# A change to a kernel

A Trainium2 kernel in Tile for eight cores. Each change is traced through the code before it is run; then its result is given, and at the end why.

## The inputs

From the reference program:

~~~python
kernel_name = 'mk_cond_resid_d2_seqx_r4_6ac598'
_drawn_inputs = setup_float32
def setup_float32(seed: int=0):
    np.random.seed(seed)
    _w = jnp.asarray
    def _rec_inputs():
        import jax
        import jax.numpy as jnp
        _rk = jax.random.key(0)
        x = 7.22e-05 + 1 * jax.random.normal(jax.random.fold_in(_rk, 1), (16, 256, 512), jnp.float32)
        _lenS = 256 - jax.random.randint(jax.random.fold_in(_rk, 7), (16,), 0, max(1, 256 // 4) + 1, jnp.int32)
        _lenS2 = 256 - jax.random.randint(jax.random.fold_in(_rk, 8), (16,), 0, max(1, 256 // 4) + 1, jnp.int32)
        cond_2048 = jax.random.bernoulli(jax.random.fold_in(_rk, 11), 0.5063, (16, 512)).astype(jnp.float32)
        return (x, cond_2048)
    x, cond_2048 = _rec_inputs()
    def _L0_cond_setup():
        import jax, jax.numpy as jnp
        import numpy as np
        NH = 8
        NEG = -1e+30
        key = jax.random.key(0)
        k1, k2, k3, k4 = jax.random.split(key, 4)
        B, D, T = (4, 256, 512)
        x = jax.random.normal(k1, (B, D, T), dtype=jnp.float32)
        mask = jax.random.randint(k2, (B, T), 0, 2).astype(jnp.float32)
        lim = float(np.sqrt(6.0 / (D + D)))
        Wq = jax.random.uniform(k3, (D, D), dtype=jnp.float32, minval=-lim, maxval=lim)
        Wo = jax.random.uniform(k4, (D, D), dtype=jnp.float32, minval=-lim, maxval=lim)
        return {'x': x, 'mask': mask, 'Wq': Wq, 'Wo': Wo}
    _L0_cond_all = _L0_cond_setup()
    _L0_cond_in = {k: v for k, v in _L0_cond_all.items() if k in ('Wq', 'Wo')}
    del _L0_cond_all
    def _L1_cond_setup():
        import jax, jax.numpy as jnp
        import numpy as np
        B, T, D = (16, 128, 512)
        key = jax.random.key(0)
        k0, k1, k2, k3 = jax.random.split(key, 4)
        scale = 1.0 / np.sqrt(D)
        return {'initial_state': jax.random.normal(k0, (B, D), jnp.float32), 'inputs': jax.random.normal(k1, (B, T, D), jnp.float32), 'W_ih': jax.random.normal(k2, (D, 3 * D), jnp.float32) * scale, 'W_hh': jax.random.normal(k3, (D, 3 * D), jnp.float32) * scale, 'b_ih': jnp.zeros((3 * D,), jnp.float32), 'b_hh': jnp.zeros((3 * D,), jnp.float32)}
    _L1_cond_all = _L1_cond_setup()
    _L1_cond_in = {k: v for k, v in _L1_cond_all.items() if k in ('W_ih', 'W_hh', 'b_ih', 'b_hh')}
    del _L1_cond_all
    return {'x': x, 'cond_2048': cond_2048, 'L0_cond_Wq': _L0_cond_in['Wq'], 'L0_cond_Wo': _L0_cond_in['Wo'], 'L1_cond_W_ih': _L1_cond_in['W_ih'], 'L1_cond_W_hh': _L1_cond_in['W_hh'], 'L1_cond_b_ih': _L1_cond_in['b_ih'], 'L1_cond_b_hh': _L1_cond_in['b_hh']}
def setup_float32(seed=0):
    import zlib
    import numpy as np
    out = dict(_drawn_inputs(seed))
    spreads = {'L1_cond_b_ih': (0.0, 0.1), 'L1_cond_b_hh': (0.0, 0.1)}
    factors = {}
    for name, (base, spread) in spreads.items():
        noise = np.random.default_rng([zlib.crc32(name.encode()), seed]).standard_normal(out[name].shape)
        drawn = base * np.exp(spread * noise) if base else spread * noise
        out[name] = jnp.asarray(drawn.astype(out[name].dtype))
    for name, factor in factors.items():
        out[name] = (out[name] * factor).astype(out[name].dtype)
    return out
def setup_inputs():
    return {k: jnp.asarray(v).astype(jnp.bfloat16) for k, v in setup_float32(0).items()}
~~~

## The kernel

This version passes the check below.

~~~python
import concourse.bass as bass
from concourse import mybir
BF = mybir.dt.bfloat16
F32 = mybir.dt.float32
I32 = mybir.dt.int32
AF = mybir.ActivationFunctionType
OP = mybir.AluOpType
AX = mybir.AxisListType
ET = mybir.EngineType
PSUM = bass.MemoryType.PSUM
L = 16
C = 16
N = 2 * C
J = 320
MID = J // 2
OFF = -500.0
SCALE = 32.0 ** -0.5
NEG = -1e30 / SCALE
SAFE = 1e26
TOL = 2.0 ** -5
GROUP = [list(range(8))]
GATES = {"r": 0, "z": 1, "n": 2}
ORDER = "raa naa rba rab nab rbb nbx zax zbx"
PIECES = ((0, 4), (4, 4), (8, 4), (12, 2), (14, 2))
def input_shard_spec():
    ax = ("core_a", "core_b", "hbm")
    return {"x": (ax, None, None), "cond_2048": (ax, None)}
class K:
    pass
def kernel(tc, ins, outs):
    nc = tc.nc
    s = K()
    s.tc, s.nc, s.out = tc, nc, outs[0]
    x, cond = ins["x"], ins["cond_2048"]
    Wq, Wo = ins["L0_cond_Wq"], ins["L0_cond_Wo"]
    Wih, Whh = ins["L1_cond_W_ih"], ins["L1_cond_W_hh"]
    bih, bhh = ins["L1_cond_b_ih"], ins["L1_cond_b_hh"]
    with tc.tile_pool(name="const", bufs=1) as cp, tc.tile_pool(name="gw", bufs=3) as s.gw, \
            tc.tile_pool(name="pp", bufs=1, space=PSUM) as s.pp:
        s.cp = cp
        s.xn = cp.tile([128, 2, 2, 512], BF, name="xn")
        s.wqn = cp.tile([128, 2, 256], BF, name="wqn")
        s.won = cp.tile([128, 2, 256], BF, name="won")
        s.maskb = cp.tile([128, 2, 512], BF, name="maskb")
        s.condr = cp.tile([2, 512], BF, name="condr")
        s.wih = cp.tile([128, 4, 1536], BF, name="wih")
        s.whh = cp.tile([128, 4, 1536], BF, name="whh")
        s.brow = cp.tile([2, 1536], BF, name="brow")
        s.ident = cp.tile([128, 128], BF, name="ident")
        s.tri = cp.tile([128, 128], BF, name="tri")
        s.ones = cp.tile([128, 512], BF, name="ones")
        s.onesc = cp.tile([128, 1], F32, name="onesc")
        s.flag = cp.tile([1, 4], I32, name="flag")
        s.fl = cp.tile([128, 8], BF, name="fl")
        s.warm = cp.tile([1, 2], F32, name="warm")
        nc.sync.dma_start(out=s.wqn[:], in_=Wq[:, :].rearrange("(k p) d -> p k d", p=128))
        nc.scalar.dma_start(out=s.xn[:, 0], in_=x[0].rearrange("(k p) t -> p k t", p=128))
        nc.sync.dma_start(out=s.condr[:], in_=cond[:, :])
        nc.sync.dma_start(out=s.xn[:, 1], in_=x[1].rearrange("(k p) t -> p k t", p=128))
        nc.sync.dma_start(out=s.maskb[:], in_=cond[:, :].unsqueeze(0).broadcast_to([128, 2, 512]))
        nc.sync.dma_start(out=s.won[:], in_=Wo[:, :].rearrange("(k p) d -> p k d", p=128))
        nc.sync.dma_start(out=s.brow[0:1, :], in_=bih[:].unsqueeze(0))
        nc.sync.dma_start(out=s.brow[1:2, :], in_=bhh[:].unsqueeze(0))
        nc.sync.dma_start(out=s.wih[:], in_=Wih[:, :].rearrange("(k p) d -> p k d", p=128))
        nc.sync.dma_start(out=s.whh[:], in_=Whh[:, :].rearrange("(k p) d -> p k d", p=128))
        nc.vector.memset(s.ones[:], 1.0)
        nc.vector.memset(s.warm[:], 0.0)
        nc.scalar.activation(s.warm[:, 1:2], s.warm[:, 0:1], AF.Exp)
        nc.gpsimd.memset(s.ident[:], 0.0)
        nc.gpsimd.affine_select(out=s.ident[:], in_=s.ident[:], compare_op=OP.not_equal, fill=1.0, base=0,
                                pattern=[[-1, 128]], channel_multiplier=1)
        nc.gpsimd.affine_select(out=s.tri[:], in_=s.ones[:, 0:128], compare_op=OP.is_ge, fill=0.0, base=0,
                                pattern=[[1, 128]], channel_multiplier=-1)
        s.x1T = cp.tile([128, 4, L, 2, C], BF, name="x1T")
        s.xc = s.x1T[:].rearrange("p k l b c -> p k (l b c)")
        s.gi = cp.tile([128, L, 12, N], BF, name="gi")
        s.wqT = cp.tile([128, 2, 256], BF, name="wqT")
        s.woT = cp.tile([128, 2, 256], BF, name="woT")
        s.V = cp.tile([128, 2, 4, 256], BF, name="V")
        s.bias = cp.tile([128, 12], F32, name="bias")
        s.bhn = cp.tile([128, 4, N], BF, name="bhn")
        s.mcol = cp.tile([128, 4, 2], BF, name="mcol")
        s.need = cp.tile([128, 1], F32, name="need")
        with tc.tile_pool(name="at", bufs=1) as s.ap, tc.tile_pool(name="aw", bufs=3) as s.aw, \
                tc.tile_pool(name="aps", bufs=3, space=PSUM) as s.sp:
            with tc.manual_schedule(engines={ET.PE, ET.DVE, ET.Activation}):
                attention(s)
        with tc.tile_pool(name="gt", bufs=1) as s.gp, tc.tile_pool(name="gps", bufs=1, space=PSUM) as s.gq:
            gru(s)
def count_flag(s, col, v):
    nc = s.nc
    ps = s.pp.tile([1, 1], F32, name="psf", tag="mm")
    nc.tensor.matmul(ps[:], v, s.onesc[:], start=True, stop=True)
    nc.vector.tensor_copy(s.flag[:, col:col + 1], ps[:])
    return lambda: nc.values_load(s.flag[0:1, col:col + 1], min_val=0, max_val=128)
def project(s, ps, l0, l1, ms, bs=(0, 2)):
    o = ps.rearrange("p m (l b c) -> p m l b c", b=2, c=C)[:, :, :, bs[0]:bs[1], :]
    for j, m in enumerate(ms):
        for k in range(4):
            s.nc.tensor.matmul(o[:, j], s.wih[:, k, m * 128:(m + 1) * 128], s.x1T[:, k, l0:l1, bs[0]:bs[1], :],
                               start=k == 0, stop=k == 3)
def place(s, eng, ps, l0, l1, ms):
    n = len(ms)
    if eng == "act":
        for j, m in enumerate(ms):
            s.nc.scalar.activation(s.gi[:, l0:l1, m, :], ps[:, j, :].rearrange("p (l n) -> p l n", n=N), AF.Identity,
                                   bias=s.bias[:, m:m + 1])
    else:
        s.nc.vector.tensor_tensor(s.gi[:, l0:l1, ms[0]:ms[0] + n, :].rearrange("p l m n -> p m l n"),
                                  ps.rearrange("p m (l n) -> p m l n", n=N),
                                  s.bias[:, ms[0]:ms[0] + n].unsqueeze(2).unsqueeze(3).broadcast_to([128, n, l1 - l0, N]),
                                  op=OP.add)
def out_proj(s, ps, ctxT, b, h, part):
    nc = s.nc
    for i in range(2):
        t = slice((2 * h + i) * 128, (2 * h + i + 1) * 128)
        if part != 1:
            for dk in range(2):
                nc.tensor.matmul(ps[:, i, dk * 128:(dk + 1) * 128], s.xn[:, b, dk, t], s.ident[:],
                                 start=i == 0 and dk == 0, stop=False)
            nc.tensor.matmul(ps[:, i, :], ctxT[:, 0, t], s.woT[:, 0, :], start=False, stop=False)
        if part != 0:
            nc.tensor.matmul(ps[:, i, :], ctxT[:, 1, t], s.woT[:, 1, :], start=False, stop=i == 1)
def put_x1T(s, ps, b, h, engs):
    for i in range(2):
        f = s.nc.scalar.copy if engs[i] == "act" else s.nc.vector.tensor_copy
        f(s.x1T[:, 2 * h + i, :, b, :], ps[:, i, :].rearrange("p (c l) -> p l c", l=L))
def attention(s):
    tc, nc, ap, aw, pp, sp, V = s.tc, s.nc, s.ap, s.aw, s.pp, s.sp, s.V
    vec, act, pool, pe = nc.vector, nc.scalar, nc.gpsimd, nc.tensor
    big = lambda: sp.tile([128, 2, 512], F32, name="s2")
    bank = lambda tag="mm": pp.tile([128, 512], F32, name="pu", tag=tag)
    copy = {"act": act.copy, "dve": vec.tensor_copy}
    jrow = ap.tile([128, 384], BF, name="jrow")
    jcol = ap.tile([128, 4], F32, name="jcol")
    mean = ap.tile([128, 1], BF, name="mean")
    Sel = ap.tile([128, 2, 4, 384], BF, name="Sel")
    SelT = [ap.tile([128, 3, 512], BF, name=f"SelT{b}") for b in range(2)]
    qc = [ap.tile([128, 2, J], BF, name=f"qc{b}") for b in range(2)]
    Vc = [ap.tile([128, 2, 8, 33], BF, name=f"Vc{b}") for b in range(2)]
    V3 = [ap.tile([128, 4, 2, 33], BF, name=f"V3{b}") for b in range(2)]
    ctx = [ap.tile([128, 3, 256], BF, name=f"ctx{b}") for b in range(2)]
    vm = [ap.tile([1, 256], BF, name=f"vm{b}") for b in range(2)]
    ctxT = [ap.tile([128, 2, 512], BF, name=f"ctxT{b}") for b in range(2)]
    rcs = ap.tile([128, 2, 4, 3, 2, 1], F32, name="rcs")
    pool.iota(jrow[:, 0:J], pattern=[[1, J]], base=-MID, channel_multiplier=0, allow_small_or_imprecise_dtypes=True)
    pool.iota(jrow[:, J:384], pattern=[[1, 384 - J]], base=256 - MID, channel_multiplier=0, allow_small_or_imprecise_dtypes=True)
    pool.iota(jcol[:, 0:2], pattern=[[128, 2]], base=-MID, channel_multiplier=1, allow_small_or_imprecise_dtypes=True)
    for h in range(2):
        r = slice(64 * h, 64 * h + 64)
        pool.iota(jcol[r, 3:4], pattern=[[0, 1]], base=256 - MID, channel_multiplier=1, allow_small_or_imprecise_dtypes=True)
    pool.iota(jcol[:, 2:3], pattern=[[0, 1]], base=J - 128 - MID, channel_multiplier=1, allow_small_or_imprecise_dtypes=True)
    pool.memset(jcol[0:64, 2:3], -1000.0)
    pool.memset(jcol[0:1, 2:3], OFF)
    pool.memset(mean[:], 1.0 / 512)
    pool.memset(s.onesc[:], 1.0)
    pool.memset(s.fl[:], 0.0)
    for b in range(2):
        pool.memset(V3[b][:], 0.0)
    wp = bank()
    def warm(n):
        for _ in range(n):
            pe.matmul(wp[:], s.ones[:, 0:128], s.ones[:], start=True, stop=True)
    def select(b):
        for k in range(4):
            vec.tensor_scalar(Sel[:, b, k, :], jrow[:], rcol[:, k, b:b + 1], None, op0=OP.is_equal)
    def turn(src, dst):
        pt = pp.tile([128, 2, 256], BF, name="pt", tag="mm")
        for dk in range(2):
            for ek in range(2):
                pe.transpose(pt[:, dk, ek * 128:(ek + 1) * 128], src[:, ek, dk * 128:(dk + 1) * 128], s.ident[:])
        act.copy(dst[:], pt[:])
    def values(b, engs):
        ps = big()
        for tb in range(4):
            for dk in range(2):
                pe.matmul(ps[:, tb // 2, 256 * (tb % 2):256 * (tb % 2) + 256], s.xn[:, b, dk, tb * 128:(tb + 1) * 128],
                          s.wqT[:, dk, :], start=dk == 0, stop=dk == 1)
        for i in range(2):
            copy[engs[i]](V[:, b, 2 * i:2 * i + 2, :], ps[:, i, :].rearrange("p (t e) -> p t e", t=2))
    def pack_q(b, engs):
        ps = big()
        for e in range(2):
            for k in range(4):
                pe.matmul(ps[:, e, 0:J], V[:, b, k, 128 * e:128 * e + 128], Sel[:, b, k, 0:J], start=k == 0, stop=k == 3)
            copy[engs[e]](qc[b][:, e, :], ps[:, e, 0:J])
    def pack_v(b, eng):
        ps = bank()
        for jt in range(2):
            for k in range(4):
                pe.matmul(ps[:, jt * 256:(jt + 1) * 256], Sel[:, b, k, jt * 128:(jt + 1) * 128], V[:, b, k],
                          start=k == 0, stop=k == 3)
        copy[eng](Vc[b][:, :, :, 0:32], ps[:].rearrange("p (t h d) -> p t h d", t=2, h=8))
    def pack_last(b, eng):
        ps = bank("pc")
        for k in range(4):
            pe.matmul(ps[:, 0:256], Sel[:, b, k, 256:384], V[:, b, k], start=k == 0, stop=k == 3)
        for k in range(4):
            pe.matmul(ps[0:1, 256:512], mean[:], V[:, b, k], start=k == 0, stop=k == 3)
        v = ps[:, 0:256].rearrange("p (g q d) -> p g q d", q=2, d=32)
        for q in range(2):
            copy[eng](V3[b][64 * q:64 * q + 64, :, q, 0:32], v[64 * q:64 * q + 64, :, q, :])
        copy[eng](vm[b][:], ps[0:1, 256:512])
    R = {}
    def ranks(b):
        r = R[b] = aw.tile([128, 512], BF, name="r")
        vec.tensor_tensor_scan(r[:], s.ones[:], s.maskb[:, b], -1.0 - MID, op0=OP.mult, op1=OP.add)
        last = r[:, 511:512]
        for t in range(2):
            vec.tensor_tensor(Vc[b][:, t, :, 32:33], jcol[:, t:t + 1].unsqueeze(2).broadcast_to([128, 8, 1]),
                              last.unsqueeze(2).broadcast_to([128, 8, 1]), op=OP.is_le)
        for q in range(2):
            h = slice(64 * q, 64 * q + 64)
            vec.tensor_tensor(V3[b][h, :, q, 32:33], jcol[h, 3:4].unsqueeze(2).broadcast_to([64, 4, 1]),
                              last[h].unsqueeze(2).broadcast_to([64, 4, 1]), op=OP.is_le)
    def spread(b):
        w = aw.tile([128, 512], BF, name="w")
        r2 = aw.tile([128, 512], BF, name="r2")
        pool.tensor_scalar(w[:], s.maskb[:, b], -2 * OFF, OFF, op0=OP.mult, op1=OP.add)
        vec.tensor_tensor(r2[:], R[b][:], w[:], op=OP.min)
        for jt in range(3):
            pool.tensor_scalar(SelT[b][:, jt, :], r2[:], jcol[:, jt:jt + 1], None, op0=OP.is_equal)
    P = {}
    def score(b, e, u):
        ps = big()
        if u == 0:
            for i in range(2):
                for q in range(2):
                    j = 32 * (2 * i + q)
                    pe.matmul(ps[64 * q:64 * q + 64, i, 0:J], qc[b][j:j + 32, e, 256:J], qc[b][j:j + 32, e, :],
                              start=True, stop=True, tile_position=(j, 64 * q))
        else:
            i, kt = (u - 1) // 2, (u - 1) % 2
            for q in range(2):
                j = 32 * (2 * i + q)
                pe.matmul(ps[:, q, 0:J], qc[b][j:j + 32, e, kt * 128:(kt + 1) * 128], qc[b][j:j + 32, e, :],
                          start=True, stop=True, tile_position=(j, 0))
        p = P[b, e, u] = aw.tile([128, 2, J], BF, name="P", bufs=10)
        act.activation(p[:], ps[:, :, 0:J], AF.Exp, scale=SCALE)
    starts = (0, 128, J - 128)
    def weigh(b, e, i):
        pc = pp.tile([128, 3, 2, 33], F32, name="pc")
        g = 2 * e + i
        for t, o in enumerate(starts):
            pe.matmul(pc[:, t], P[b, e, 0][:, i, o:o + 128], V3[b][:, g], start=True, stop=False)
            for kt in range(2):
                for q in range(2):
                    pe.matmul(pc[:, t, q, :], P[b, e, 1 + 2 * i + kt][:, q, o:o + 128], Vc[b][:, kt, 2 * g + q, :],
                              start=False, stop=kt == 1 and q == 1)
        rc = rcs[:, b, g]
        vec.reciprocal(rc, pc[:, :, :, 32:33])
        vec.tensor_tensor(ctx[b][:, :, 64 * g:64 * g + 64].rearrange("p t (q d) -> p t q d", q=2), pc[:, :, :, 0:32],
                          rc.broadcast_to([128, 3, 2, 32]), op=OP.mult)
        if i == 1:
            vec.tensor_copy(ctx[b][0:1, 2, 128 * e:128 * e + 128], vm[b][:, 128 * e:128 * e + 128])
    def unpack(b, e, eng):
        o = bank()
        for jt in range(3):
            pe.matmul(o[:], ctx[b][:, jt, e * 128:(e + 1) * 128], SelT[b][:, jt, :], start=jt == 0, stop=jt == 2)
        copy[eng](ctxT[b][:, e, :], o[:])
    def project_out(b, h, engs):
        o = bank()[:].rearrange("p (i d) -> p i d", i=2)
        out_proj(s, o, ctxT[b], b, h, 2)
        put_x1T(s, o, b, h, engs)
    def small():
        ps = pp.tile([128, 12, 2], F32, name="psb", tag="mm")
        for m in range(12):
            pe.matmul(ps[:, m, :], s.brow[:, m * 128:(m + 1) * 128], s.ones[0:2, 0:2] if m < 8 else s.ident[0:2, 0:2],
                      start=True, stop=True)
        vec.tensor_copy(s.bias[:], ps[:, :, 0])
        vec.tensor_copy(s.bhn[:], ps[:, 8:12, 1:2].broadcast_to([128, 4, N]))
    warm(6)
    ps = pp.tile([128, 2, 4, 2], F32, name="psm", tag="pc")
    for k in range(4):
        pe.matmul(ps[:, 0, k, :], s.condr[:, k * 128:(k + 1) * 128], s.ident[0:2, 0:2], start=True, stop=True)
    vec.tensor_copy(s.mcol[:], ps[:, 0])
    rcol = ap.tile([128, 4, 2], F32, name="rcol")
    wcol = ap.tile([128, 4, 2], F32, name="wcol")
    vec.tensor_scalar(wcol[:], s.mcol[:], -2 * OFF, OFF, op0=OP.mult, op1=OP.add)
    warm(1)
    turn(s.wqn, s.wqT)
    for k in range(4):
        pe.matmul(ps[:, 1, k, :], s.tri[:], s.mcol[:, k, :], start=True, stop=k == 0)
        for i in range(k):
            pe.matmul(ps[:, 1, k, :], s.ones[:, 0:128], s.mcol[:, i, :], start=False, stop=i == k - 1)
    vec.scalar_tensor_tensor(rcol[:], ps[:, 1], -1.0 - MID, wcol[:], op0=OP.add, op1=OP.min)
    cmax = ap.tile([128, 4], F32, name="cmax")
    select(0)
    values(0, ("act", "dve"))
    select(1)
    vec.tensor_reduce(cmax[:, 0:1], ps[:, 1], axis=AX.XY, op=OP.max)
    values(1, ("act", "act"))
    pack_q(0, ("act", "dve"))
    pack_v(0, "dve")
    score(0, 0, 0)
    score(0, 0, 1)
    pack_last(0, "dve")
    ranks(0)
    score(0, 0, 2)
    pack_q(1, ("dve", "dve"))
    score(0, 0, 3)
    spread(0)
    score(0, 0, 4)
    weigh(0, 0, 0)
    pack_v(1, "dve")
    score(0, 1, 0)
    score(0, 1, 1)
    weigh(0, 0, 1)
    pack_last(1, "dve")
    score(0, 1, 2)
    ranks(1)
    score(0, 1, 3)
    weigh(0, 1, 0)
    unpack(0, 0, "dve")
    score(0, 1, 4)
    score(1, 0, 0)
    score(1, 0, 1)
    spread(1)
    turn(s.won, s.woT)
    weigh(0, 1, 1)
    score(1, 0, 2)
    unpack(0, 1, "dve")
    score(1, 0, 3)
    project_out(0, 0, ("dve", "dve"))
    score(1, 0, 4)
    weigh(1, 0, 0)
    score(1, 1, 0)
    project_out(0, 1, ("dve", "dve"))
    score(1, 1, 1)
    weigh(1, 0, 1)
    score(1, 1, 2)
    small()
    score(1, 1, 3)
    unpack(1, 0, "dve")
    weigh(1, 1, 0)
    score(1, 1, 4)
    act.activation(s.warm[:, 1:2], P[1, 1, 4][0:1, 0, 0:1], AF.Sigmoid)
    X, Y = big(), big()
    gates = [(X[:, 0, :], range(0, 4)), (Y[:, 0, :], range(4, 8)), (X[:, 1, :], range(8, 12))]
    gates = [(p.rearrange("p (m n) -> p m n", m=4), ms) for p, ms in gates]
    for p, ms in gates:
        project(s, p, 0, 4, ms, (0, 1))
    weigh(1, 1, 1)
    Z = big()[:].rearrange("p h (i d) -> p h i d", i=2)
    for h in range(2):
        out_proj(s, Z[:, h], ctxT[1], 1, h, 0)
    unpack(1, 1, "dve")
    for h in range(2):
        out_proj(s, Z[:, h], ctxT[1], 1, h, 1)
        put_x1T(s, Z[:, h], 1, h, ("act", "dve"))
    for (p, ms), eng in zip(gates, ("dve", "act", "dve")):
        project(s, p, 0, 4, ms, (1, 2))
        place(s, eng, p, 0, 4, ms)
    m1 = ap.tile([128, 8], F32, name="m1")
    r1 = ap.tile([128, 48], F32, name="r1")
    mc = s.mcol[:].rearrange("p k b -> p (k b)")
    rv = rcs[:].rearrange("p b g t q o -> p (b g t q o)")
    vec.scalar_tensor_tensor(m1[:], mc, 1.0, mc, op0=OP.subtract, op1=OP.mult)
    vec.tensor_reduce(cmax[:, 1:2], m1[:], axis=AX.X, op=OP.max, apply_absolute_value=True)
    vec.tensor_scalar(cmax[:, 0:1], cmax[:, 0:1], J + 0.5, None, op0=OP.is_gt)
    vec.tensor_scalar(cmax[:, 1:2], cmax[:, 1:2], 0.0, None, op0=OP.is_gt)
    vec.tensor_scalar(r1[:], rv, 2.0, None, op0=OP.is_le)
    vec.scalar_tensor_tensor(r1[:], rv, 1.0 / SAFE, r1[:], op0=OP.is_ge, op1=OP.mult)
    vec.tensor_reduce(cmax[:, 2:3], r1[:], axis=AX.X, op=OP.min)
    vec.tensor_scalar(cmax[:, 2:3], cmax[:, 2:3], 0.5, None, op0=OP.is_lt)
    vec.reduce_max(s.need[:], cmax[:, 0:3], axis=AX.X)
    vec.tensor_copy(s.fl[:, 1:2], s.need[:])
def attention_max(s):
    tc, nc, pp = s.tc, s.nc, s.gq
    with tc.tile_pool(name="mt", bufs=1) as mp, tc.tile_pool(name="mw", bufs=2) as mw:
        wqp = mp.tile([128, 2, 4, 2, 64], BF, name="wqp")
        qa = mp.tile([128, 2, 4, 512], BF, name="qa")
        ka = mp.tile([128, 2, 4, 512], BF, name="ka")
        xm = mp.tile([128, 2, 2, 512], BF, name="xm")
        nrow = mp.tile([1, 2, 512], BF, name="nrow")
        orow = mp.tile([1, 4, 512], BF, name="orow")
        ctx = mp.tile([128, 2, 4, 256], BF, name="ctxm")
        ctxT = mp.tile([128, 2, 2, 512], BF, name="ctxTm")
        V = mp.tile([128, 8, 8, 33], BF, name="Vm")
        nc.vector.memset(V[:, :, :, 32:33], 1.0)
        nc.vector.tensor_copy(V[:, :, :, 0:32], s.V[:].rearrange("p b t (h d) -> p (b t) h d", d=32))
        nc.vector.memset(orow[:], 1.0)
        nc.vector.memset(wqp[:], 0.0)
        for dk in range(2):
            nc.vector.tensor_copy(wqp[:, dk, :, :, 0:32], s.wqT[:, dk, :].rearrange("p (g s d) -> p g s d", g=4, s=2))
        nc.vector.tensor_scalar(nrow[:], s.maskb[0:1], NEG * -1.0, NEG, op0=OP.mult, op1=OP.add)
        for b in range(2):
            nc.vector.tensor_tensor(xm[:, b], s.xn[:, b], s.maskb[:, b:b + 1, :].broadcast_to([128, 2, 512]), op=OP.mult)
            for g in range(4):
                ps = pp.tile([128, 512], F32, name="ps1", tag="pr0")
                for dk in range(2):
                    nc.tensor.matmul(ps[:], wqp[:, dk, g].rearrange("p s d -> p (s d)"), xm[:, b, dk, :],
                                     start=dk == 0, stop=dk == 1)
                for q in range(2):
                    r = slice(64 * q, 64 * q + 32)
                    nc.vector.tensor_copy(ka[r, b, g, :], ps[r, :])
                    nc.vector.tensor_copy(qa[r, b, g, :], ka[r, b, g, :])
            for base in (32, 96):
                nc.sync.dma_start(out=ka[base:base + 1, b], in_=nrow[:, b:b + 1, :].broadcast_to([1, 4, 512]))
                nc.sync.dma_start(out=qa[base:base + 1, b], in_=s.maskb[0:1, b:b + 1, :].broadcast_to([1, 4, 512]))
                nc.sync.dma_start(out=ka[base + 1:base + 2, b], in_=orow[:])
        for b in range(2):
            for g in range(4):
                mx = mw.tile([128, 2, 4], F32, name="mx")
                for q in range(2):
                    r = slice(64 * q, 64 * q + 33)
                    for qt in range(4):
                        s1 = pp.tile([128, 512], F32, name="s1", tag=f"pr{qt % 2}")
                        nc.tensor.matmul(s1[:], qa[r, b, g, qt * 128:(qt + 1) * 128], ka[r, b, g, :], start=True, stop=True)
                        nc.vector.reduce_max(mx[:, q, qt:qt + 1], s1[:], axis=AX.X)
                nm = mw.tile([128, 8], BF, name="nm")
                nc.vector.tensor_scalar(nm[:], mx[:].rearrange("p s q -> p (s q)"), -1.0, None, op0=OP.mult)
                pt = pp.tile([8, 128], BF, name="ptm", tag="pn0")
                nc.tensor.transpose(pt[:], nm[:], s.ident[:])
                nmT = mw.tile([8, 128], BF, name="nmT")
                nc.vector.tensor_copy(nmT[:], pt[:])
                P = mw.tile([128, 4, 2, 512], BF, name="Pm")
                for q in range(2):
                    r = slice(64 * q, 64 * q + 34)
                    nc.sync.dma_start(out=qa[64 * q + 33:64 * q + 34, b, g].rearrange("o (q k) -> o q k", q=4),
                                      in_=nmT[4 * q:4 * q + 4, :])
                    for kt in range(4):
                        s2 = pp.tile([128, 512], F32, name="s2m", tag=f"pz{kt % 2}")
                        nc.tensor.matmul(s2[:], ka[r, b, g, kt * 128:(kt + 1) * 128], qa[r, b, g, :], start=True, stop=True)
                        nc.scalar.activation(P[:, kt, q], s2[:], AF.Exp, scale=SCALE)
                pc = pp.tile([128, 4, 2, 33], F32, name="pcm", tag="pn1")
                for q in range(2):
                    for qt in range(4):
                        for kt in range(4):
                            nc.tensor.matmul(pc[:, qt, q, :], P[:, kt, q, qt * 128:(qt + 1) * 128], V[:, 4 * b + kt, 2 * g + q, :],
                                             start=kt == 0, stop=kt == 3)
                rc = mw.tile([128, 4, 2, 1], F32, name="rcm")
                nc.vector.reciprocal(rc[:], pc[:, :, :, 32:33])
                nc.vector.tensor_tensor(ctx[:, b, :, 64 * g:64 * g + 64].rearrange("p t (q d) -> p t q d", q=2),
                                        pc[:, :, :, 0:32], rc[:].broadcast_to([128, 4, 2, 32]), op=OP.mult)
        for b in range(2):
            for ek in range(2):
                pt = pp.tile([128, 512], BF, name="ptc", tag=f"pz{ek}")
                for tb in range(4):
                    nc.tensor.transpose(pt[:, tb * 128:(tb + 1) * 128], ctx[:, b, tb, ek * 128:(ek + 1) * 128], s.ident[:])
                nc.vector.tensor_copy(ctxT[:, b, ek, :], pt[:])
            for h in range(2):
                ps = pp.tile([128, 2, 256], F32, name="pom", tag=f"pr{h}")
                out_proj(s, ps[:], ctxT[:, b], b, h, 2)
                put_x1T(s, ps[:], b, h, ("act", "dve"))
        for g in range(4):
            for a in range(3):
                ps = pp.tile([128, 4, 4 * N], F32, name="pgm", tag=f"pz{a % 2}")
                ms = range(4 * a, 4 * a + 4)
                project(s, ps[:], 4 * g, 4 * g + 4, ms)
                place(s, "dve", ps[:], 4 * g, 4 * g + 4, ms)
def gru(s):
    tc, nc, gp, gw, pp, gq, gi, xc = s.tc, s.nc, s.gp, s.gw, s.pp, s.gq, s.gi, s.xc
    H = [gp.tile([128, 2, L, N], BF, name=f"H{i}") for i in range(2)]
    E = [[gp.tile([128, 2, 2, C + 1], BF, name=f"E{j}{i}") for i in range(2)] for j in range(3)]
    O = [gp.tile([32 * n, 512], BF, name=f"O{l}") for l, n in PIECES]
    every = [gp.tile([32 * n, 8, 512], BF, name=f"every{l}") for l, n in PIECES]
    everyf = gp.tile([128, 8, 8], BF, name="everyf")
    mc = s.mcol[:].rearrange("p (i k) b -> p i k b", i=2)
    for i in range(2):
        nc.gpsimd.memset(E[0][i][:], 0.0)
        for j in range(3):
            nc.gpsimd.tensor_copy(E[j][i][:, :, :, 0], mc[:, i])
    def step(t, hin, hout):
        ps, cnt = {}, {}
        for a, nm in ((0, "r"), (2, "n"), (1, "z")):
            for i in range(2):
                p = ps[a, i] = gq.tile([128, 2, N], F32, name=f"p{nm}{i}")
                src = gi[:, t, a * 4 + 2 * i:a * 4 + 2 * i + 2, :] if a < 2 else s.bhn[:, 2 * i:2 * i + 2, :]
                nc.tensor.matmul(p[:], s.ident[:], src, start=True, stop=False)
        for tok in ORDER.split():
            a = GATES[tok[0]]
            for m in {"a": (0, 1), "b": (2, 3)}[tok[1]]:
                for k in {"a": (0, 1), "b": (2, 3), "x": (0, 1, 2, 3)}[tok[2]]:
                    cnt[a, m // 2] = cnt.get((a, m // 2), 0) + 1
                    nc.tensor.matmul(ps[a, m // 2][:, m % 2, :], s.whh[:, k, (a * 4 + m) * 128:(a * 4 + m + 1) * 128],
                                     hin[k // 2][:, k % 2], start=False, stop=cnt[a, m // 2] == 8)
        tl = lambda nm, dt=BF: [gw.tile([128, 2, N], dt, name=f"{nm}{i}") for i in range(2)]
        v = lambda a: a[:].rearrange("p k (b c) -> p k b c", b=2)
        r, t1, t2, n, m1, zc, zh = tl("r", F32), tl("t1"), tl("t2"), tl("n"), tl("m1"), tl("zc"), tl("zh")
        for i in range(2):
            nc.scalar.activation(r[i][:], ps[0, i][:], AF.Sigmoid)
        for i in range(2):
            nc.vector.tensor_tensor(t1[i][:], ps[2, i][:], r[i][:], op=OP.mult)
            nc.vector.tensor_tensor(t2[i][:], t1[i][:], gi[:, t, 8 + 2 * i:10 + 2 * i, :], op=OP.add)
        for i in range(2):
            nc.scalar.activation(zc[i][:], ps[1, i][:], AF.Sigmoid, scale=-1.0)
            nc.scalar.activation(n[i][:], t2[i][:], AF.Tanh)
        for i in range(2):
            nc.vector.scalar_tensor_tensor(v(zh[i]), v(zc[i]), 1.0, hin[i], op0=OP.subtract, op1=OP.mult)
        for i in range(2):
            nc.vector.tensor_tensor(m1[i][:], zc[i][:], n[i][:], op=OP.mult)
            nc.vector.tensor_tensor(hout[i], v(m1[i]), v(zh[i]), op=OP.subtract)
    def at(t):
        return [H[i][:, :, t, :].rearrange("p k (b c) -> p k b c", b=2) for i in range(2)]
    def sweep(Ein, Eout, after=None):
        for t in range(L):
            hin = [e[:, :, :, 0:C] for e in Ein] if t == 0 else at(t - 1)
            hout = [e[:, :, :, 1:C + 1] for e in Eout] if t == L - 1 and Eout else at(t)
            step(t, hin, hout)
            if after:
                after(t)
    def jump(ends, starts, dm):
        d = gw.tile([128, 2, 2, 2, C - 1], F32, name="d")
        for i in range(2):
            nc.vector.tensor_tensor(d[:, i], ends[i][:, :, :, 0:C - 1], starts[i][:, :, :, 1:C], op=OP.subtract)
        mx = gw.tile([128, 1], F32, name="mx")
        nc.vector.tensor_reduce(mx[:], d[:].rearrange("p i a b c -> p (i a b c)"), axis=AX.X, op=OP.max, apply_absolute_value=True)
        nc.vector.tensor_scalar(dm, mx[:], TOL, None, op0=OP.is_gt)
    od = s.out[:, :, :].rearrange("r c t -> (r c) t").rearrange("(r n l) t -> l n r t", r=8, l=L)
    def send(dst, src):
        with tc.collective(replica_groups=GROUP, shared_outs=[dst[:]], sems=1) as cc:
            (recv,) = cc.sems
            cc.remote_dma_broadcast_einops(dst[:], src[:], remote_sem=recv, repeat="R p f -> S p R f")
            cc.wait_inc(recv, 16, acquire=[dst[:]])
    def piece(i):
        l, n = PIECES[i]
        cut = i == len(PIECES) - 1
        for h in range(2 if cut else 1):
            ks = range(2 * h, 2 * h + 2) if cut else range(4)
            po = pp.tile([32 * n, len(ks), 128], F32, name="po", tag="pc" if h else "mm")
            for j, k in enumerate(ks):
                nc.tensor.matmul(po[:, j, :], xc[:, k, l * N:(l + n) * N], s.ident[:], start=True, stop=False)
                nc.tensor.matmul(po[:, j, :], H[k // 2][:, k % 2, l:l + n, :].rearrange("p l n -> p (l n)"), s.ident[:],
                                 start=False, stop=True)
            o = O[i][:, ks[0] * 128:(ks[-1] + 1) * 128]
            (nc.vector.tensor_copy if h else nc.scalar.copy)(o, po[:].rearrange("p k d -> p (k d)"))
        send(every[i], O[i])
        for q in range(n):
            nc.sync.dma_start(out=od[l + q], in_=every[i][32 * q:32 * q + 32])
    def lump(t):
        m = 3 * (t % 4)
        g = 4 * (t // 4 + 1)
        ps = pp.tile([128, 3, 4 * N], F32, name="psg", tag="pc" if t % 2 else "mm")
        project(s, ps[:], g, g + 4, range(m, m + 3))
        place(s, "act", ps[:], g, g + 4, range(m, m + 3))
    def first(t):
        if t < 12:
            lump(t)
    sweep(E[0], E[1], first)
    def second(t):
        for i, (l, n) in enumerate(PIECES):
            if t == min(l + n, L - 1) and l + n < L:
                piece(i)
    sweep(E[1], None, second)
    jump(at(L - 1), E[1], s.fl[:, 0:1])
    piece(len(PIECES) - 1)
    send(everyf, s.fl)
    bad = gw.tile([128, 1], F32, name="bad")
    nc.vector.reduce_max(bad[:], everyf[:], axis=AX.XY)
    again = count_flag(s, 1, bad[:])()
    with tc.If(again > 0):
        for i in range(2):
            nc.vector.tensor_copy(E[2][i][:, :, :, 1:C + 1], at(L - 1)[i])
        need = count_flag(s, 0, s.need[:])()
        with tc.If(need > 0):
            attention_max(s)
            for i in range(2):
                nc.vector.memset(E[2][i][:, :, :, 1:C + 1], 0.0)
        sweep(E[2], E[1])
        bad2 = gw.tile([128, 1], F32, name="bad2")
        jump([e[:, :, :, 1:C + 1] for e in E[1]], E[2], bad2[:])
        more = count_flag(s, 2, bad2[:])()
        with tc.If(more > 0):
            with tc.For_i(0, C // 2, 1):
                sweep(E[1], E[2])
                sweep(E[2], E[1])
        for i in range(2):
            nc.vector.tensor_copy(at(L - 1)[i], E[1][i][:, :, :, 1:C + 1])
        for i in range(len(PIECES)):
            piece(i)
~~~

## The check

Each version is built for the chip and then run in the instruction-level simulator with its race detector on. The run must end, and the outputs must be finite and agree with the reference within bounds. A version can fail by a data race, a semaphore race, a deadlock, NaN or inf, wrong values, a read of memory that it has not written, or a refusal by the build. The simulator fills memory that was never written with NaN and refuses most reads of bytes that still belong to an earlier tile. Tile gives a tile its slot at its first write; tiles of one tag take their slots in the order in which the code first writes them, while other ready work may be reordered; a deadlock over slots is found when the kernel is built.

## Change 1, to the kernel above

~~~diff
--- before.py
+++ after.py
@@ -81,8 +81,10 @@
         s.bhn = cp.tile([128, 4, N], BF, name="bhn")
         s.mcol = cp.tile([128, 4, 2], BF, name="mcol")
         s.need = cp.tile([128, 1], F32, name="need")
+        s.H = [cp.tile([128, 2, L, N], BF, name=f"H{i}") for i in range(2)]
+        s.E = [[cp.tile([128, 2, 2, C + 1], BF, name=f"E{j}{i}") for i in range(2)] for j in range(3)]
         with tc.tile_pool(name="at", bufs=1) as s.ap, tc.tile_pool(name="aw", bufs=3) as s.aw, \
-                tc.tile_pool(name="aps", bufs=3, space=PSUM) as s.sp:
+                tc.tile_pool(name="aps", bufs=6, space=PSUM) as s.sp:
             with tc.manual_schedule(engines={ET.PE, ET.DVE, ET.Activation}):
                 attention(s)
         with tc.tile_pool(name="gt", bufs=1) as s.gp, tc.tile_pool(name="gps", bufs=1, space=PSUM) as s.gq:
@@ -128,7 +130,7 @@
 def attention(s):
     tc, nc, ap, aw, pp, sp, V = s.tc, s.nc, s.ap, s.aw, s.pp, s.sp, s.V
     vec, act, pool, pe = nc.vector, nc.scalar, nc.gpsimd, nc.tensor
-    big = lambda: sp.tile([128, 2, 512], F32, name="s2")
+    big = lambda: sp.tile([128, 512], F32, name="s1")
     bank = lambda tag="mm": pp.tile([128, 512], F32, name="pu", tag=tag)
     copy = {"act": act.copy, "dve": vec.tensor_copy}
     jrow = ap.tile([128, 384], BF, name="jrow")
@@ -157,7 +159,7 @@
     pool.memset(s.fl[:], 0.0)
     for b in range(2):
         pool.memset(V3[b][:], 0.0)
-    wp = bank()
+    wp = big()
     def warm(n):
         for _ in range(n):
             pe.matmul(wp[:], s.ones[:, 0:128], s.ones[:], start=True, stop=True)
@@ -171,19 +173,20 @@
                 pe.transpose(pt[:, dk, ek * 128:(ek + 1) * 128], src[:, ek, dk * 128:(dk + 1) * 128], s.ident[:])
         act.copy(dst[:], pt[:])
     def values(b, engs):
-        ps = big()
-        for tb in range(4):
-            for dk in range(2):
-                pe.matmul(ps[:, tb // 2, 256 * (tb % 2):256 * (tb % 2) + 256], s.xn[:, b, dk, tb * 128:(tb + 1) * 128],
-                          s.wqT[:, dk, :], start=dk == 0, stop=dk == 1)
-        for i in range(2):
-            copy[engs[i]](V[:, b, 2 * i:2 * i + 2, :], ps[:, i, :].rearrange("p (t e) -> p t e", t=2))
+        for i in range(2):
+            ps = big()
+            for t in range(2):
+                tb = 2 * i + t
+                for dk in range(2):
+                    pe.matmul(ps[:, 256 * t:256 * t + 256], s.xn[:, b, dk, tb * 128:(tb + 1) * 128], s.wqT[:, dk, :],
+                              start=dk == 0, stop=dk == 1)
+            copy[engs[i]](V[:, b, 2 * i:2 * i + 2, :], ps[:].rearrange("p (t e) -> p t e", t=2))
     def pack_q(b, engs):
-        ps = big()
         for e in range(2):
+            ps = big()
             for k in range(4):
-                pe.matmul(ps[:, e, 0:J], V[:, b, k, 128 * e:128 * e + 128], Sel[:, b, k, 0:J], start=k == 0, stop=k == 3)
-            copy[engs[e]](qc[b][:, e, :], ps[:, e, 0:J])
+                pe.matmul(ps[:, 0:J], V[:, b, k, 128 * e:128 * e + 128], Sel[:, b, k, 0:J], start=k == 0, stop=k == 3)
+            copy[engs[e]](qc[b][:, e, :], ps[:, 0:J])
     def pack_v(b, eng):
         ps = bank()
         for jt in range(2):
@@ -192,7 +195,7 @@
                           start=k == 0, stop=k == 3)
         copy[eng](Vc[b][:, :, :, 0:32], ps[:].rearrange("p (t h d) -> p t h d", t=2, h=8))
     def pack_last(b, eng):
-        ps = bank("pc")
+        ps = big()
         for k in range(4):
             pe.matmul(ps[:, 0:256], Sel[:, b, k, 256:384], V[:, b, k], start=k == 0, stop=k == 3)
         for k in range(4):
@@ -201,11 +204,18 @@
         for q in range(2):
             copy[eng](V3[b][64 * q:64 * q + 64, :, q, 0:32], v[64 * q:64 * q + 64, :, q, :])
         copy[eng](vm[b][:], ps[0:1, 256:512])
+    def start():
+        mc = s.mcol[:].rearrange("p (i k) b -> p i k b", i=2)
+        for i in range(2):
+            pool.memset(s.E[0][i][:], 0.0)
+            for j in range(3):
+                pool.tensor_copy(s.E[j][i][:, :, :, 0], mc[:, i])
     R = {}
     def ranks(b):
         r = R[b] = aw.tile([128, 512], BF, name="r")
         vec.tensor_tensor_scan(r[:], s.ones[:], s.maskb[:, b], -1.0 - MID, op0=OP.mult, op1=OP.add)
-        last = r[:, 511:512]
+    def count(b):
+        last = R[b][:, 511:512]
         for t in range(2):
             vec.tensor_tensor(Vc[b][:, t, :, 32:33], jcol[:, t:t + 1].unsqueeze(2).broadcast_to([128, 8, 1]),
                               last.unsqueeze(2).broadcast_to([128, 8, 1]), op=OP.is_le)
@@ -222,21 +232,20 @@
             pool.tensor_scalar(SelT[b][:, jt, :], r2[:], jcol[:, jt:jt + 1], None, op0=OP.is_equal)
     P = {}
     def score(b, e, u):
-        ps = big()
-        if u == 0:
-            for i in range(2):
+        ps = [big(), big()]
+        for i in range(2):
+            if u == 0:
                 for q in range(2):
                     j = 32 * (2 * i + q)
-                    pe.matmul(ps[64 * q:64 * q + 64, i, 0:J], qc[b][j:j + 32, e, 256:J], qc[b][j:j + 32, e, :],
+                    pe.matmul(ps[i][64 * q:64 * q + 64, 0:J], qc[b][j:j + 32, e, 256:J], qc[b][j:j + 32, e, :],
                               start=True, stop=True, tile_position=(j, 64 * q))
-        else:
-            i, kt = (u - 1) // 2, (u - 1) % 2
-            for q in range(2):
-                j = 32 * (2 * i + q)
-                pe.matmul(ps[:, q, 0:J], qc[b][j:j + 32, e, kt * 128:(kt + 1) * 128], qc[b][j:j + 32, e, :],
+            else:
+                j, kt = 64 * ((u - 1) // 2) + 32 * i, (u - 1) % 2
+                pe.matmul(ps[i][:, 0:J], qc[b][j:j + 32, e, kt * 128:(kt + 1) * 128], qc[b][j:j + 32, e, :],
                           start=True, stop=True, tile_position=(j, 0))
         p = P[b, e, u] = aw.tile([128, 2, J], BF, name="P", bufs=10)
-        act.activation(p[:], ps[:, :, 0:J], AF.Exp, scale=SCALE)
+        for i in range(2):
+            act.activation(p[:, i, :], ps[i][:, 0:J], AF.Exp, scale=SCALE)
     starts = (0, 128, J - 128)
     def weigh(b, e, i):
         pc = pp.tile([128, 3, 2, 33], F32, name="pc")
@@ -253,8 +262,8 @@
                           rc.broadcast_to([128, 3, 2, 32]), op=OP.mult)
         if i == 1:
             vec.tensor_copy(ctx[b][0:1, 2, 128 * e:128 * e + 128], vm[b][:, 128 * e:128 * e + 128])
-    def unpack(b, e, eng):
-        o = bank()
+    def unpack(b, e, eng, o=None):
+        o = o or bank()
         for jt in range(3):
             pe.matmul(o[:], ctx[b][:, jt, e * 128:(e + 1) * 128], SelT[b][:, jt, :], start=jt == 0, stop=jt == 2)
         copy[eng](ctxT[b][:, e, :], o[:])
@@ -278,76 +287,78 @@
     wcol = ap.tile([128, 4, 2], F32, name="wcol")
     vec.tensor_scalar(wcol[:], s.mcol[:], -2 * OFF, OFF, op0=OP.mult, op1=OP.add)
     warm(1)
-    turn(s.wqn, s.wqT)
     for k in range(4):
         pe.matmul(ps[:, 1, k, :], s.tri[:], s.mcol[:, k, :], start=True, stop=k == 0)
         for i in range(k):
             pe.matmul(ps[:, 1, k, :], s.ones[:, 0:128], s.mcol[:, i, :], start=False, stop=i == k - 1)
+    turn(s.wqn, s.wqT)
+    warm(1)
     vec.scalar_tensor_tensor(rcol[:], ps[:, 1], -1.0 - MID, wcol[:], op0=OP.add, op1=OP.min)
     cmax = ap.tile([128, 4], F32, name="cmax")
     select(0)
     values(0, ("act", "dve"))
+    values(1, ("act", "act"))
     select(1)
-    vec.tensor_reduce(cmax[:, 0:1], ps[:, 1], axis=AX.XY, op=OP.max)
-    values(1, ("act", "act"))
     pack_q(0, ("act", "dve"))
-    pack_v(0, "dve")
+    ranks(0)
+    pack_v(0, "act")
     score(0, 0, 0)
+    pack_q(1, ("dve", "dve"))
     score(0, 0, 1)
     pack_last(0, "dve")
-    ranks(0)
+    count(0)
     score(0, 0, 2)
-    pack_q(1, ("dve", "dve"))
+    spread(0)
     score(0, 0, 3)
-    spread(0)
+    pack_v(1, "dve")
     score(0, 0, 4)
     weigh(0, 0, 0)
-    pack_v(1, "dve")
+    pack_last(1, "dve")
     score(0, 1, 0)
+    weigh(0, 0, 1)
     score(0, 1, 1)
-    weigh(0, 0, 1)
-    pack_last(1, "dve")
+    ranks(1)
+    count(1)
     score(0, 1, 2)
-    ranks(1)
+    unpack(0, 0, "dve")
     score(0, 1, 3)
     weigh(0, 1, 0)
-    unpack(0, 0, "dve")
     score(0, 1, 4)
+    turn(s.won, s.woT)
     score(1, 0, 0)
+    weigh(0, 1, 1)
     score(1, 0, 1)
     spread(1)
-    turn(s.won, s.woT)
-    weigh(0, 1, 1)
+    start()
+    unpack(0, 1, "dve")
     score(1, 0, 2)
-    unpack(0, 1, "dve")
+    project_out(0, 0, ("dve", "dve"))
     score(1, 0, 3)
-    project_out(0, 0, ("dve", "dve"))
+    weigh(1, 0, 0)
     score(1, 0, 4)
-    weigh(1, 0, 0)
+    project_out(0, 1, ("dve", "dve"))
     score(1, 1, 0)
-    project_out(0, 1, ("dve", "dve"))
+    weigh(1, 0, 1)
     score(1, 1, 1)
-    weigh(1, 0, 1)
+    small()
+    vec.tensor_reduce(cmax[:, 0:1], rcol[:], axis=AX.XY, op=OP.max)
     score(1, 1, 2)
-    small()
+    unpack(1, 0, "dve")
     score(1, 1, 3)
-    unpack(1, 0, "dve")
     weigh(1, 1, 0)
     score(1, 1, 4)
-    act.activation(s.warm[:, 1:2], P[1, 1, 4][0:1, 0, 0:1], AF.Sigmoid)
-    X, Y = big(), big()
-    gates = [(X[:, 0, :], range(0, 4)), (Y[:, 0, :], range(4, 8)), (X[:, 1, :], range(8, 12))]
-    gates = [(p.rearrange("p (m n) -> p m n", m=4), ms) for p, ms in gates]
+    act.activation(s.warm[:, 1:2], P[1, 1, 4][0:1, 1, 0:1], AF.Sigmoid)
+    Z = [bank()[:].rearrange("p (i d) -> p i d", i=2), big()[:].rearrange("p (i d) -> p i d", i=2)]
+    gates = [(big()[:].rearrange("p (m n) -> p m n", m=4), range(a, a + 4)) for a in (0, 4, 8)]
     for p, ms in gates:
         project(s, p, 0, 4, ms, (0, 1))
+    for h in range(2):
+        out_proj(s, Z[h], ctxT[1], 1, h, 0)
     weigh(1, 1, 1)
-    Z = big()[:].rearrange("p h (i d) -> p h i d", i=2)
+    unpack(1, 1, "dve", big())
     for h in range(2):
-        out_proj(s, Z[:, h], ctxT[1], 1, h, 0)
-    unpack(1, 1, "dve")
-    for h in range(2):
-        out_proj(s, Z[:, h], ctxT[1], 1, h, 1)
-        put_x1T(s, Z[:, h], 1, h, ("act", "dve"))
+        out_proj(s, Z[h], ctxT[1], 1, h, 1)
+        put_x1T(s, Z[h], 1, h, ("act", "act") if h else ("dve", "dve"))
     for (p, ms), eng in zip(gates, ("dve", "act", "dve")):
         project(s, p, 0, 4, ms, (1, 2))
         place(s, eng, p, 0, 4, ms)
@@ -357,7 +368,7 @@
     rv = rcs[:].rearrange("p b g t q o -> p (b g t q o)")
     vec.scalar_tensor_tensor(m1[:], mc, 1.0, mc, op0=OP.subtract, op1=OP.mult)
     vec.tensor_reduce(cmax[:, 1:2], m1[:], axis=AX.X, op=OP.max, apply_absolute_value=True)
-    vec.tensor_scalar(cmax[:, 0:1], cmax[:, 0:1], J + 0.5, None, op0=OP.is_gt)
+    vec.tensor_scalar(cmax[:, 0:1], cmax[:, 0:1], J - 0.5 - MID, None, op0=OP.is_gt)
     vec.tensor_scalar(cmax[:, 1:2], cmax[:, 1:2], 0.0, None, op0=OP.is_gt)
     vec.tensor_scalar(r1[:], rv, 2.0, None, op0=OP.is_le)
     vec.scalar_tensor_tensor(r1[:], rv, 1.0 / SAFE, r1[:], op0=OP.is_ge, op1=OP.mult)
@@ -451,16 +462,10 @@
                 place(s, "dve", ps[:], 4 * g, 4 * g + 4, ms)
 def gru(s):
     tc, nc, gp, gw, pp, gq, gi, xc = s.tc, s.nc, s.gp, s.gw, s.pp, s.gq, s.gi, s.xc
-    H = [gp.tile([128, 2, L, N], BF, name=f"H{i}") for i in range(2)]
-    E = [[gp.tile([128, 2, 2, C + 1], BF, name=f"E{j}{i}") for i in range(2)] for j in range(3)]
+    H, E = s.H, s.E
     O = [gp.tile([32 * n, 512], BF, name=f"O{l}") for l, n in PIECES]
     every = [gp.tile([32 * n, 8, 512], BF, name=f"every{l}") for l, n in PIECES]
     everyf = gp.tile([128, 8, 8], BF, name="everyf")
-    mc = s.mcol[:].rearrange("p (i k) b -> p i k b", i=2)
-    for i in range(2):
-        nc.gpsimd.memset(E[0][i][:], 0.0)
-        for j in range(3):
-            nc.gpsimd.tensor_copy(E[j][i][:, :, :, 0], mc[:, i])
     def step(t, hin, hout):
         ps, cnt = {}, {}
         for a, nm in ((0, "r"), (2, "n"), (1, "z")):
~~~

### Trace

1. Hunks in diff order.
 - `kernel`: `s.H` (two tiles) and `s.E` (six tiles) move into `cp`; pool `aps` goes from 3 to 6 bufs.
 - `big`: from [128, 2, 512] F32 under tag `s2` to [128, 512] F32 under tag `s1`.
 - `wp`: from tag `mm` to `s1`.
 - `values`, `pack_q`, `score`: one-bank tiles; `score` issues two Exp per P tile.
 - `pack_last`: from tag `pc` to `s1`.
 - `start()`: the Pool initialisation of E, moved out of `gru`.
 - `ranks` is split into `ranks` and `count`.
 - `unpack` takes an optional tile `o`.
 - The main sequence is reordered; `cmax` column 0 now reduces `rcol`; the tail gets a new `Z` and `gates`; the threshold changes.
 - `gru`: takes H and E from `s`, and its initialisation is removed.

2. PSUM space. [128, 512] F32 is 2048 bytes, one bank. Six `s1` banks plus `mm` and `pc` make 8, and the old layout was 3 × 2 + 2 = 8. After the attention pools close, `gps` opens p{r,n,z}{0,1}, six banks, 8 again. It fits exactly.

3. SBUF. Each H is 2·16·32·2 = 2048 bytes and each E is 136 bytes. These now also live during attention, about 5 KiB. The const pool is near 60 KiB (wih, whh and gi at 12 KiB each lead it), far below the limit.

4. `values`. For i=0, t=0,1 gives tb=0,1; for i=1, tb=2,3. Columns 256t to 256t+256 fill all 512, and the copy goes to `V[:, b, 2*i:2*i+2, :]`, the same blocks as before. `pack_q` writes 0:320 and copies 0:320, so no unwritten column is read.

5. `score`. The old row was 32(2i+q) with i=(u-1)//2 and bank q. The new `j` is `64 * ((u - 1) // 2) + 32 * i`, with i in q's role. For u=4, i=1: j=96, kt=1, which matches the old values. P's middle index is q for u>0, as `weigh` reads `P[b, e, 1 + 2 * i + kt][:, q, ...]`, and i for u=0, as it reads `P[b, e, 0][:, i, ...]`. Both halves are written before `weigh`.

6. Do two row tiles collide in one bank? At u=0, q=0 writes partitions 0-63 and q=1 writes 64-127 of `ps[i]`, from different row tiles. The Trainium skill's PSUM page quotes the vendor's guide, by which different row tiles may not access one bank at the same time; its measured error is for one bank × quadrant. Here the quadrants are disjoint. At u>0 the two row tiles use separate tiles, so separate banks. The split adds no new sharing: the old bank i held the same two q writes. A small doubt remains on the vendor's wording.

7. Slots of `s1`, in order of first write: wp; values(0) 2; values(1) 2; pack_q(0) 2; score(0,0,0) 2; pack_q(1) 2; score(0,0,1) 2; pack_last(0); and so on. pack_q(0)'s first tile is the sixth; its second needs wp's slot. wp's last write is the `warm(1)` after `turn`, which precedes `values(0)` on PE, so wp is free. Every later tile finds a slot at the latest when the tiles six or more back are released, and their readers (an Exp, or a DVE or ACT copy) stand earlier in program order. No cycle arises here.

8. Tail slots. `Z` and `gates` are called early but take slots at first write: gates 3, then Z[1], then the `unpack(1, 1, "dve", big())` tile. Five are live until the places, out of six; the two score(1,1,4) tiles are freed by their Exps, which need nothing later. Z[0] is `mm`; the previous `mm` tile is unpack(1,0)'s, freed by its DVE copy. Z[0] is held from `out_proj(..., 0)` to `put_x1T`. Does any `mm` tile come between? weigh uses `pc`, and unpack(1,1) brings its own tile, so `o or bank()` never calls `bank()`, given that a tile object counts as true. No deadlock.

9. Tag `pc`. psm is last read by the `rcol` instruction, because the reduction moved to `rcol[:]`. The next `pc` user is weigh(0,0,0), well later. It would have been trouble had the late reduction kept reading `ps[:, 1]`; it does not.

10. P slots, 10. The five of (0,0) plus (0,1,0) are allocated when weigh(0,0,1) frees the first five. Then 011 to 014 and 100 come before weigh(0,1,1). The peak is about 6, under 10.

11. Order of producers under the manual schedule.
 - weigh(0,0,0): needs `count(0)`, pack_v(0), pack_last(0) and P 0,1,2; all earlier.
 - weigh(0,0,1): after score(0,0,4).
 - weigh(0,1,0): after score(0,1,3).
 - weigh(0,1,1): after score(0,1,4).
 - weigh(1,0,0): needs pack_v(1), pack_last(1), `count(1)` and P(1,0,0..2); it stands after score(1,0,3).
 - weigh(1,0,1) follows score(1,0,4); weigh(1,1,0) follows score(1,1,3); weigh(1,1,1) follows score(1,1,4).
 - unpack(0,0): needs ctx columns 0:128 (weigh 000, 001) and spread(0); done.
 - project_out(0,0): after unpack(0,1) and `turn(s.won, ...)`.
 - unpack(1,0): after weigh(1,0,1) and spread(1).
 - The gates' first project reads x1T with b=0, filled by project_out(0,0) and (0,1).
 - `small` precedes every `place`.

12. Accumulation bits. Gates: each m starts with k==0, which clears the bits of its own bank only, after the earlier groups finished; the data stays. The second project overwrites other columns. Z: `start` only at i=0, dk=0, so the other columns find clear bits and overwrite, and part 1 adds. Between the two parts no other matmul writes these banks. In `pack_last` the second group starts after the first one ended. This agrees with the Trainium skill's PSUM rules for zero regions.

13. Threshold. `rcol` is min(count−161, ±500), with +500 where the mask is 1. Its maximum over partitions is total−161. The test `> J - 0.5 - MID` = 159.5 gives total > 320.5, the old `J + 0.5`. The reduction is per partition, and the flag is summed over partitions by `count_flag`, so one partition suffices. `rcol` has bufs=1 and is never rewritten.

14. `start()` and E. `pool.memset(s.E[0][i][:], 0.0)`, then the copies of `mc[:, i]`, shape [128, 2, 2], into column 0. mcol was written by DVE at the beginning. Operands are SBUF only, so Pool is legal. Memset and copy cover the same partitions per core. E[1] columns 1.. come from the first sweep, and E[2]'s from the copy inside the If. H is written at step t - 1 before `at(t - 1)` reads it at step t. Tile orders the reads in `gru` behind these writes by the tiles' histories.

15. Vc is now written by ACT (0:32, batch 0) and DVE (column 32). The byte ranges are disjoint, and `weigh` waits on both. `ranks(0)` earlier reads only maskb and ones; `count` reads the same `R[b]`.

16. Bank conflicts in the tail: put_x1T of Z[0] on DVE runs beside PE writing Z[1], in a different bank; the places read gate banks after their last project. Each gate owns a bank.

17. Weighing. No fault was followed to a failure. The riskiest new access is Z[0] sitting in the only `mm` slot while ctxT[1] is still being finished; `unpack(1, 1, "dve", big())` closes it. Residual doubt lies in the exact 8-bank fill under the in-order schedule. A pass is forecast.

Verdict before the run: it passes the check (chance of passing: 88 in 100).

### Result

The version passed the check.

## Why change 1 passed

A near version deadlocked:

~~~text
concourse.bass_interp.DeadlockException: Deadlock detected!
Tile pt_223 (needed by I-224, InstMatmult from kernel.py::173) is waiting for a slot of tag 'mm' of pool 'pp' (bufs=1); all of that tag's slots are held by pu_196.
If the tiles on a line above must be live at the same time, raise bufs= for their tag or give some of them another tag.
Core 0, ins I-225, InstMatmult from kernel.py::173 deadlocked waiting for instruction I-224, InstMatmult from kernel.py::173 to start in instruction I-225
Core 0, ins I-226, InstMatmult from kernel.py::173 deadlocked waiting for instruction I-225, InstMatmult from kernel.py::173 to start in instruction I-226
[cut]
~~~

From that version to this one:

~~~diff
--- before.py
+++ after.py
@@ -160,5 +160,5 @@
     for b in range(2):
         pool.memset(V3[b][:], 0.0)
-    wp = bank()
+    wp = big()
     def warm(n):
         for _ in range(n):
~~~

The place that could most easily have broken is the warm-up tile. This change adds a second `warm(1)` after `turn(s.wqn, s.wqT)`, so `wp` stays live across `turn`, whose `pt` tile uses tag `mm` of `pp`, with one slot. `wp = big()` puts `wp` in the six-slot tag `s1` and leaves `mm` free for `pt`.

The near version keeps `wp = bank()`, whose default tag is `mm`. Its message says `pt_223` waits for a slot of `mm`, all held by `pu_196`. `wp` is `pu_196`: it is the only `pu` tile of `mm` that the code creates before that `turn`, and from its creation to that of `pt` the code makes 26 tiles and instructions, just as many as the numbers 197 to 222. The slot is released only after the later `warm(1)`, which the PE order puts behind the transposes that wait for it. That is the cycle. Tile found it in building, so no program exists.

In `s1` the circle does not return. `wp` takes one slot, `values(0)` and `values(1)` take four, and the first tile of `pack_q(0)` takes the sixth. The second needs the slot of `wp`, whose last matmul already stands before `values(0)`.

The kernel before the change also had `wp = bank()`, but its last `warm(1)` stood before `turn`, which protected it. The deciding rule, from the message and the code: where the engine keeps program order, a tile that is written before another tile and last used, by the same engine that first writes the other tile, after that first write cannot share a one-slot tag with it.

The trace in hindsight. The forecast was right. Step 7 decided it: it put `wp` in `s1` and set its last write before `values(0)`. It did not ask what the `warm(1)` after `turn` would have done under tag `mm`, so the risk the near version shows was closed without being named; step 17 ranked `Z[0]` higher.

Step 8, "Five are live until the places", is false: `put_x1T` frees `Z[1]` and the copy in `unpack` frees its tile, so only the three gate tiles last that long. Step 10, "The peak is about 6", is false: the peak of live P tiles in program order is 5, because `weigh(0,0,0)` frees two before `score(0,1,0)`. Its clause that `weigh(0,0,1)` "frees the first five" is false for the same reason: that call frees the remaining three.

The doubt of step 17 about eight full banks is settled for the build. The vendor's wording in step 6 is not run on a chip.

To carry over. When a reordering moves the last use of a tile past another tile's first write, check that the two do not share a tag with a single slot, scratch tiles that nobody reads included.
